# A change to a kernel

A Trainium2 kernel in Tile. Each change is traced through the code before it is run; then its result is given, and at the end why.

## The inputs

The reference program's inputs, by name, type and shape:

~~~text
L0_attn_x: float32 [8, 512, 128]
L0_attn_time_maa_x: float32 [1, 1, 128]
L0_attn_time_maa: float32 [4, 1, 1, 128]
L0_attn_time_maa_w1: float32 [128, 128]
L0_attn_time_maa_w2: float32 [4, 128, 32]
L0_attn_time_decay: float32 [1, 1, 128]
L0_attn_time_decay_w1: float32 [64, 128]
L0_attn_time_decay_w2: float32 [128, 64]
L0_attn_time_aaaaa: float32 [1, 1, 128]
L0_attn_time_aaa_w1: float32 [16, 128]
L0_attn_time_aaa_w2: float32 [128, 16]
L0_attn_time_kkk_w1: float32 [16, 128]
L0_attn_time_kkk_w2: float32 [128, 16]
L0_attn_gate_w1: float32 [128, 128]
L0_attn_gate_w2: float32 [128, 128]
L0_attn_time_misc_a: float32 [1, 1, 128]
L0_attn_ma_w1: float32 [16, 128]
L0_attn_ma_w2: float32 [128, 16]
L0_attn_time_misc_k: float32 [1, 1, 128]
L0_attn_mk_w1: float32 [16, 128]
L0_attn_mk_w2: float32 [128, 16]
L0_attn_receptance: float32 [128, 128]
L0_attn_key_w: float32 [128, 128]
L0_attn_value: float32 [128, 128]
L0_attn_output: float32 [128, 128]
L0_attn_ln_w: float32 [128]
L0_attn_ln_b: float32 [128]
L0_attn_time_faaaa: float32 [128]
L0_ffn_Wr: float32 [48, 128]
L0_ffn_W1: float32 [48, 4, 128, 128]
L0_ffn_b1: float32 [48, 4, 128]
L0_ffn_W2: float32 [48, 4, 128, 32]
L0_ffn_b2: float32 [48, 4, 32]
L1_attn_Wq: float32 [256, 128]
L1_attn_Wk: float32 [256, 128]
L1_attn_Wv: float32 [128, 128]
L1_attn_Wo: float32 [128, 128]
L1_ffn_Wg: float32 [128, 8]
L1_ffn_W1: float32 [8, 128, 512]
L1_ffn_b1: float32 [8, 512]
L1_ffn_W2: float32 [8, 512, 128]
L1_ffn_b2: float32 [8, 128]
L2_attn_qkv_w: float32 [128, 384]
L2_attn_qkv_b: float32 [384]
L2_attn_out_w: float32 [128, 128]
L2_attn_out_b: float32 [128]
L2_attn_g_attn: float32 [128]
L2_attn_b_attn: float32 [128]
L2_attn_g1: float32 [128]
L2_attn_b1: float32 [128]
L2_attn_g2: float32 [128]
L2_attn_b2: float32 [128]
L2_attn_w_ctx: float32 [128, 128]
L2_attn_w_x: float32 [128, 128]
L2_attn_b_inl: float32 [128]
L2_attn_ff_w1: float32 [128, 512]
L2_attn_ff_b1: float32 [512]
L2_attn_ff_w2: float32 [512, 128]
L2_attn_ff_b2: float32 [128]
L2_ffn_w1_w: float32 [512, 128]
L2_ffn_w1_s: float32 [512]
L2_ffn_w2_w: float32 [512, 128]
L2_ffn_w2_s: float32 [512]
L2_ffn_h1_w: float32 [512, 512]
L2_ffn_h1_s: float32 [512]
L2_ffn_h2_w: float32 [512, 512]
L2_ffn_h2_s: float32 [512]
L2_ffn_w3_w: float32 [128, 512]
L2_ffn_w3_s: float32 [128]
L3_attn_W_in: float32 [128, 812]
L3_attn_W_out: float32 [256, 128]
L3_attn_dt_bias: float32 [4]
L3_attn_B_bias: float32 [4, 128]
L3_attn_C_bias: float32 [4, 128]
L3_attn_B_norm_w: float32 [128]
L3_attn_C_norm_w: float32 [128]
L3_attn_D: float32 [4]
L3_ffn_Wq: float32 [128, 128]
L3_ffn_Wk: float32 [128, 128]
L3_ffn_Wv: float32 [128, 128]
L3_ffn_Wo: float32 [128, 128]
L3_ffn_Wff: float32 [128, 128]
~~~

## The kernel

This version passes the check below. Parts that the changes do not touch are left out, as marked.

~~~python
from contextlib import ExitStack, contextmanager
from itertools import chain
import numpy as np
import concourse.bass as bass
import concourse.tile as tile
from concourse import mybir
from concourse.masks import make_identity
F32 = mybir.dt.float32
BF16 = mybir.dt.bfloat16
I32 = mybir.dt.int32
U32 = mybir.dt.uint32
AF = mybir.ActivationFunctionType
ALU = mybir.AluOpType
AX = mybir.AxisListType
PSUM = bass.MemoryType.PSUM
DRAM = bass.MemoryType.DRAM
P = 128
B = 8
T = 512
C = 128
N = B * T
NT = N // P
JT = T // P
H = 16
LAG = 2
# ... lines 26 to 31 left out
        self.parts, self.at, self.n = [], {}, 0
    def add(self, name, a, row=0):
        assert a.ndim == 2 and row + a.shape[0] <= P
        self.parts.append((a, row, self.n))
        self.at[name] = (row, a.shape[0], self.n, a.shape[1])
# ... lines 37 to 44 left out
        self.t, self.at = tile_, at
# ... lines 46 to 52 left out
def bc(ap, axis, n):
    a = ap.unsqueeze(axis)
    shape = list(a.shape)
    shape[axis] = n
    return a.to_broadcast(shape)
class Kern:
    def __init__(self, ctx, tc):
        self.ctx, self.tc, self.nc = ctx, tc, tc.nc
        nc = self.nc
        self.pers = ctx.enter_context(tc.tile_pool(name="pers", bufs=1))
        self.ps = None
        self.dram = ctx.enter_context(tc.tile_pool(name="dram", bufs=1, space=DRAM))
        self.ident = self.pers.tile([P, P], F32, name="ident")
# ... lines 66 to 70 left out
    def banks(self, name, **bufs):
        with self.tc.tile_pool(name=name, bufs=1, space=PSUM) as pool:
            old, self.ps = self.ps, (pool, bufs)
            yield
            self.ps = old
    def psum(self, tag, shape):
        pool, bufs = self.ps
        return pool.tile(list(shape), F32, tag=tag, name=tag, bufs=bufs[tag])
    def pa(self, shape=(P, 512)):
        return self.psum("pa", shape)
    def pf(self, shape=(P, 512)):
# ... lines 82 to 84 left out
    def evac(self, out, in_):
        self.n_evac += 1
        if self.n_evac % 2:
            self.nc.scalar.copy(out, in_)
        else:
            self.nc.vector.tensor_copy(out, in_)
# ... lines 91 to 98 left out
    def layernorm(self, pool, x, xn, eps, nt=NT, group=16):
        nc = self.nc
        st = pool.tile([P, nt, 6], F32, name="ln_st")
        var, r, mr = (pool.tile([P, nt], F32, name="ln_" + n) for n in ("var", "r", "mr"))
        for g in range(0, nt, group):
            sl = slice(g, g + group)
            for j in range(g, g + group):
                nc.vector.bn_stats(st[:, j, :], x[:, j, :])
            mean = lambda i: st[:, sl, 3 * i + 1]
            dev = lambda i: st[:, sl, 3 * i + 2]
            nc.vector.tensor_tensor(r[:, sl], mean(0), mean(1), ALU.subtract)
            nc.vector.tensor_tensor(r[:, sl], r[:, sl], r[:, sl], ALU.mult)
            nc.vector.tensor_tensor(var[:, sl], dev(0), dev(1), ALU.add)
            nc.vector.scalar_tensor_tensor(var[:, sl], r[:, sl], C / 4.0, var[:, sl], ALU.mult, ALU.add)
            nc.vector.tensor_tensor(mr[:, sl], mean(0), mean(1), ALU.add)
            nc.scalar.activation(r[:, sl], var[:, sl], AF.Sqrt, bias=eps, scale=1.0 / C)
            nc.vector.reciprocal(r[:, sl], r[:, sl])
            nc.vector.scalar_tensor_tensor(mr[:, sl], mr[:, sl], -0.5, r[:, sl], ALU.mult, ALU.mult)
            for j in range(g, g + group):
                w, b = r[:, j : j + 1], mr[:, j : j + 1]
                if j % 8 < 5:
                    nc.vector.tensor_scalar(xn[:, j, :], x[:, j, :], w, b, ALU.mult, ALU.add)
                else:
                    nc.scalar.activation(xn[:, j, :], x[:, j, :], AF.Identity, scale=w, bias=b)
    def to_features(self, src, dst, nt=NT, scale=None, bias=None):
        nc = self.nc
        for g in range(0, nt, 4):
            ps = self.psum("pa" if "pa" in self.ps[1] else "pf", (P, 4, P))
            for i in range(4):
                nc.tensor.transpose(ps[:, i, :], src[:, g + i, :], self.ident)
            out = dst[:, g * P : (g + 4) * P]
            flat = ps.rearrange("p a b -> p (a b)")
            if scale is not None:
                nc.vector.tensor_scalar(out, flat, scale, bias, ALU.mult, ALU.add)
            else:
                self.evac(out, flat)
# ... lines 135 to 157 left out
    def score(self, kT, qT, g, i0, n_heads, c0, m, q0, pu, stop=True):
# ... lines 159 to 163 left out
    def weigh(self, po, va, at_, i0, n_heads, q0, first, last):
        m = T - q0
        for i in range(n_heads):
            o = slice((i0 + i) * 32, (i0 + i) * 32 + 32)
            self.nc.tensor.matmul(
                po[o, q0:], va[:, i, :], at_[:, i, 0:m], start=first, stop=last
            )
    def normalize(self, pool, out, po, count=None, more=None):
        nc = self.nc
        oT = pool.tile([P, T], F32, name="oT_n")
        self.evac(oT, po)
        ps = self.pf((P, JT, P))
# ... lines 176 to 191 left out
        bufs = [pool.tile([P, JT, H, 32], F32, name=f"{name}{i}") for i in range(2)]
# ... lines 193 to 197 left out
    def project(self, pool, src, w, out, bias=None):
        nc = self.nc
        sT = pool.tile([P, JT * P], F32, name="proj_t")
        self.to_features(src, sT, nt=JT)
        ps = self.pf((P, JT, C))
# ... lines 203 to 229 left out
    one = np.zeros((P, 1), np.float32)
    one[96] = 1.0
# ... lines 232 to 242 left out
    one = np.zeros((64, 1), np.float32)
    one[48] = 1.0
# ... lines 245 to 264 left out
def layer0(k, x, A, at):
# ... lines 266 to 269 left out
    with ExitStack() as ctx:
# ... lines 271 to 273 left out
        cn = k.load_consts(cp, A["c0"], at, "c0")
        xT = cp.tile([P, B, T + 1], F32, name="xT0")
# ... lines 276 to 378 left out
        with tc.tile_pool(name="l0a", bufs=2) as tp, tc.tile_pool(name="l0a1", bufs=1) as tp1:
# ... lines 380 to 438 left out
        ep = pool("l0e", 2)
# ... lines 440 to 555 left out
        for jt in range(JT):
# ... lines 557 to 666 left out
    one = np.zeros((4, 2, 16, 2), np.float32)
# ... lines 668 to 680 left out
def choose1(k, cn, xT, idx, gate):
    nc, tc = k.nc, k.tc
    M = E1 * NT
    with tc.tile_pool(name="ch", bufs=1) as pool, tc.tile_pool(name="ch2", bufs=2) as pool2:
        tl = lambda name, shape, dt=F32: pool.tile([P, *shape], dt, name=name)
        ps = k.pa((P, NT, E1))
# ... lines 687 to 726 left out
        ps = k.pa()
# ... lines 728 to 777 left out
            slots = pool2.tile([P, P], F32, name="slots")
# ... lines 779 to 785 left out
class Layer1:
    def __init__(self, k, cp, x, A, at):
# ... lines 788 to 791 left out
        self.cn = k.load_consts(cp, A["c1"], at, "c1")
        self.xT = cp.tile([P, N], F32, name="xT1")
        self.s = cp.tile([P, NT, C], F32, name="s1")
        self.idx = cp.tile([P, E1, 8], I32, name="idx1")
        self.gate = cp.tile([P, E1, 8], F32, name="gate1")
        self.va2 = [cp.tile([P, JT, H * 9 + 23], F32, name=f"va1{i}") for i in range(2)]
# ... lines 798 to 804 left out
        with tc.tile_pool(name="l1a", bufs=2) as tp, tc.tile_pool(name="l1a1", bufs=1) as tp1:
# ... lines 806 to 818 left out
    def choice_and_experts(self):
        k, nc, cn, A = self.k, self.k.nc, self.cn, self.A
# ... lines 821 to 823 left out
        with k.tc.tile_pool(name="l1w", bufs=2) as wp, k.tc.tile_pool(name="l1e", bufs=2) as ep:
# ... lines 825 to 875 left out
    def begin(self, b):
        k, nc, cn, qp, xT = self.k, self.k.nc, self.cn, self.qp, self.xT
        q = self.q[b] = {}
        tk = slice(b * T, (b + 1) * T)
        q["qT"] = qp.tile([P, 4, T], F32, name="qT1")
        q["kT"] = qp.tile([P, 2, T], F32, name="kT1")
        for t in range(2):
            ts = slice(t * P, (t + 1) * P)
            ps = k.pa()
            nc.tensor.matmul(ps, cn["Wk"][:, ts], xT[:, tk], start=True, stop=True)
            k.evac(q["kT"][:, t, :], ps)
            yield
            ps = k.pa()
            nc.tensor.matmul(ps, cn["Wq"][:, ts], xT[:, tk], start=True, stop=True)
            for v in range(2):
                own = cn["own"][:, v : v + 1]
                if v:
                    nc.vector.tensor_scalar(q["qT"][:, 2 * t + v, :], ps, own, None, ALU.mult)
                else:
                    nc.scalar.activation(q["qT"][:, 2 * t + v, :], ps, AF.Copy, scale=own)
            yield
        V = qp.tile([P, JT, C], F32, name="V1", bufs=1)
        ps = k.pa((P, JT, C))
        for j in range(JT):
            t0 = (b * JT + j) * P
            nc.tensor.matmul(ps[:, j, :], xT[:, t0 : t0 + P], cn["Wv"], start=True, stop=True)
        nc.vector.tensor_copy(V, ps)
        nc.gpsimd.tensor_copy(
            self.by_head(self.va2[b % 2])[:, :, :, 0:8], V.rearrange("p j (h d) -> p j h d", d=8)
        )
        yield
        ps = k.pa((P, JT, C))
        nc.tensor.matmul(ps, k.half_causal, V, start=True, stop=False)
        for j in range(JT - 1):
            nc.tensor.matmul(
                ps[:, j + 1 :, :], k.half, bc(V[:, j, :], 1, JT - 1 - j), start=False, stop=(j == JT - 2)
            )
        q["hb"] = qp.tile([P, JT, C], F32, name="hb1")
        k.evac(q["hb"], ps)
        q["yb"] = self.yp.tile([P, JT, C], F32, name="yb1")
        yield
# ... lines 917 to 921 left out
        for i, pu in pairs:
# ... lines 923 to 928 left out
        for i, pu in pairs:
# ... lines 930 to 940 left out
        va = self.va2[b % 2]
        if kc == 0:
            q["po"] = k.pf()
        po = q["po"]
# ... lines 945 to 951 left out
            q["oT"] = self.yp.tile([P, T], F32, name="oT1")
            k.evac(q["oT"], po)
    def group(self, b, g):
        k, nc, cn, yp, q = self.k, self.k.nc, self.cn, self.yp, self.q[b]
        oT = q["oT"]
        ps = k.pa((P, JT, P))
# ... lines 958 to 960 left out
        of = lambda a: a.rearrange("p t (a i v d) -> p t a i v d", a=2, i=4, v=2)[:, :, g // 2, :, g % 2, :]
# ... lines 962 to 973 left out
        ps = k.pa((P, JT, C))
# ... lines 975 to 978 left out
def layer1(k, x, A, at):
    nc, tc = k.nc, k.tc
    with ExitStack() as ctx:
        ctx.enter_context(k.banks("l1p", pu=2, pf=1, pa=3))
        pool = lambda name, bufs=1: ctx.enter_context(tc.tile_pool(name=name, bufs=bufs))
        L = Layer1(k, pool("l1c"), x, A, at)
        work = ExitStack()
        L.pools(lambda name, bufs: work.enter_context(tc.tile_pool(name=name, bufs=bufs)))
        work.enter_context(tc.manual_schedule(engines={mybir.EngineType.PE}))
        units = [(b, g, kc) for b in range(B) for g in range(4) for kc in range(JT)]
        for _ in L.begin(0):
            pass
        side = L.choice_and_experts()
        held = {}
        front = back = iter(())
        for u in range(len(units) + LAG):
            if u < len(units):
                b, g, kc = units[u]
# ... lines 997 to 1007 left out
        for _ in chain(back, side):
# ... lines 1009 to 1017 left out
def pack2(i):
# ... lines 1019 to 1024 left out
    one = np.zeros((4, 32, 2), np.float32)
    for v in range(2):
        one[:, v * 8 : v * 8 + 8, v] = 1.0
    one = one.reshape(P, 2)
# ... lines 1029 to 1055 left out
class BySequence:
    def layernorm(self, x, xn):
        nc = self.k.nc
        s1 = self.sp2.tile([P, JT], F32, name="s1")
        nc.vector.tensor_reduce(s1, x, AX.X, ALU.add)
        nc.vector.tensor_scalar(s1, s1, 1.0 / C, None, ALU.mult)
        nc.vector.tensor_tensor(xn, x, bc(s1, 2, C), ALU.subtract)
        r, v = self.rms(xn, JT, 1e-5)
        nc.vector.tensor_tensor(xn, xn, bc(r, 2, C), ALU.mult)
        return r, v
    def power(self, v):
        r = self.sp2.tile(list(v.shape), F32, name="rs")
        self.k.nc.gpsimd.tensor_tensor(r, v, self.k.minus_half.to_broadcast(list(v.shape)), ALU.pow)
        return r
    def rms(self, x, n, eps, floor=False):
        nc = self.k.nc
        sq = self.tp.tile([P, n, C], F32, name="sq", bufs=1)
        nc.scalar.activation(sq, x, AF.Square)
        ss = self.sp2.tile([P, n], F32, name="ss")
        nc.vector.tensor_reduce(ss, sq, AX.X, ALU.add)
        if floor:
            nc.vector.tensor_scalar(ss, ss, eps * eps, None, ALU.max)
        else:
            nc.vector.tensor_scalar(ss, ss, 1.0 / C, eps, ALU.mult, ALU.add)
        return self.power(ss), ss
class Layer2(BySequence):
    def __init__(self, k, ctx, x, A, at):
# ... lines 1083 to 1086 left out
        self.cn = cn = k.load_consts(cp, A["c2"], at[0], "c2")
# ... lines 1088 to 1097 left out
        self.va2 = [cp.tile([P, JT, H * 9 + 23], F32, name=f"va2{i}") for i in range(2)]
# ... lines 1099 to 1104 left out
        self.sp2 = pool("p", 2)
        self.tp = pool("t", 2)
        self.ep = pool("e", LAG + 2)
# ... lines 1108 to 1111 left out
    def begin(self, b):
        k, nc, cn, tp = self.k, self.k.nc, self.cn, self.tp
        q = self.q[b] = {}
        bt = slice(b * JT, (b + 1) * JT)
        xn = q["xn"] = tp.tile([P, JT, C], F32, name="xn2", bufs=3)
# ... lines 1117 to 1126 left out
        q["xT"] = tp.tile([P, T], F32, name="xT2", bufs=1)
# ... lines 1128 to 1130 left out
        k.to_features(h, xa, nt=JT, scale=cn["g_attn"], bias=cn["b_attn"])
        nc.gpsimd.tensor_tensor(xn, xn, bc(cn["out_b"], 1, JT), ALU.add)
        yield
        q["qT"] = tp.tile([P, 4, T], F32, name="qT2")
        q["kT"] = tp.tile([P, 2, T], F32, name="kT2")
# ... lines 1136 to 1146 left out
                    nc.vector.tensor_scalar(q["qT"][:, g, :], ps, own, bq, ALU.mult, ALU.add)
# ... lines 1148 to 1150 left out
        ps = k.pa((P, JT, C))
# ... lines 1152 to 1159 left out
    def ffn(self, b):
        k, nc, fn, tp = self.k, self.k.nc, self.fn, self.tp
# ... lines 1162 to 1164 left out
        for o in range(4):
# ... lines 1166 to 1169 left out
            th = tp.tile([P, T], F32, name="th2")
# ... lines 1171 to 1174 left out
        for n in ("h1", "h2"):
            src, hA = hA, hid()
# ... lines 1177 to 1184 left out
        ps = k.pa((P, JT, C))
# ... lines 1186 to 1193 left out
    def strip_scores(self, a, b, g, c0, m, q0, pu, i0, stop=True):
# ... lines 1195 to 1197 left out
    def maxima(self, b, g, qt):
        k, nc, q = self.k, self.k.nc, self.q[b]
        qT, kT = q["qT"][:, g, :], q["kT"][:, g // 2, :]
        m = (qt + 1) * P
        pairs = [(i, k.pu(2)) for i in (0, 2)]
        for i, pu in pairs:
            self.strip_scores(qT, kT, g, qt * P, m, 0, pu, i, stop=False)
        for i, pu in pairs:
            for w in range(2):
                nc.tensor.matmul(pu[:, w, qt * P : m], k.ident_b, k.neg_b, start=False, stop=True)
        for i, pu in pairs:
            top = self.mpad[g % 2][:, qt, :].rearrange("p (i c) -> p i c", c=32)
            nc.vector.tensor_reduce(top[:, i : i + 2, 16], pu[:, :, 0:m], AX.X, ALU.max)
    def put_maxima(self, b, g):
        k, nc, qT = self.k, self.k.nc, self.q[b]["qT"][:, g, :]
        ps = k.pa((P, JT, P))
# ... lines 1214 to 1221 left out
        for i, pu in pairs:
            self.strip_scores(q["kT"][:, g // 2, :], q["qT"][:, g, :], g, kc * P, m, kc * P, pu, i)
        for i, pu in pairs:
# ... lines 1225 to 1227 left out
    def sums(self, b, g, kc, at_):
        k, nc, cn, tp, q = self.k, self.k.nc, self.cn, self.tp, self.q[b]
        va = self.va2[b % 2]
        if kc == 0:
            q["po"] = k.pf()
        po = q["po"]
        heads = [8 * (g // 2) + 2 * i + g % 2 for i in range(4)]
# ... lines 1235 to 1239 left out
        if kc == JT - 1:
            q["oT"] = tp.tile([P, T], F32, name="oT2")
            k.evac(q["oT"], po)
    def group(self, b, g):
        k, nc, cn, tp, q = self.k, self.k.nc, self.cn, self.tp, self.q[b]
        oT = q["oT"]
        ps = k.pa((P, JT, P))
# ... lines 1247 to 1259 left out
        ps = k.pa((P, JT, C))
        for j in range(JT):
            nc.tensor.matmul(ps[:, j, :], sT[:, j * P : (j + 1) * P], cn["out_w"], start=True, stop=True)
        nc.vector.tensor_tensor(q["xn"], q["xn"], ps, ALU.add)
        ps = k.pa()
        nc.tensor.matmul(ps, cn["out_w"], sT, start=True, stop=True)
        q["ctx"] = tp.tile([P, T], F32, name="ctx2")
        nc.scalar.activation(q["ctx"], ps, AF.Identity, bias=self.out_bc, scale=100.0)
        yield
    def rest(self, b):
        k, nc, cn, tp, q = self.k, self.k.nc, self.cn, self.tp, self.q.pop(b)
        xn = q["xn"]
        h = tp.tile([P, JT, C], F32, name="hr2", bufs=1)
        X = [tp.tile([P, T], F32, name=f"X2_{i}") for i in range(2)]
# ... lines 1274 to 1276 left out
        k.to_features(h, X[0], nt=JT, scale=self.g1[:, 0:1], bias=self.g1[:, 1:2])
# ... lines 1278 to 1292 left out
        ps = k.pa((P, JT, P))
# ... lines 1294 to 1296 left out
        self.layernorm(xn, h)
        yield
        yield
        k.to_features(h, hT, nt=JT, scale=cn["g2"], bias=cn["b2"])
        nc.gpsimd.tensor_tensor(xn, xn, bc(cn["ff_b2"], 1, JT), ALU.add)
        yield
        hid = tp.tile([P, 4, T], F32, name="hid2", bufs=3)
        for o in range(4):
            ps = k.pa()
            nc.tensor.matmul(ps, cn["ff_w1"][:, o * P : (o + 1) * P], hT, start=True, stop=True)
            nc.scalar.activation(hid[:, o, :], ps, AF.Gelu, bias=cn["ff_b1"][:, o : o + 1])
        yield
        ps = k.pa((P, JT, C))
# ... lines 1310 to 1315 left out
        nc.vector.tensor_tensor(xn, xn, ps, ALU.add)
        f = q["f"]
        th = tp.tile([P, JT, C], F32, name="th2")
        nc.scalar.activation(th, f, AF.Tanh, scale=0.5)
        nc.vector.scalar_tensor_tensor(th, th, 1.0, f, ALU.add, ALU.mult)
        nc.vector.scalar_tensor_tensor(th, th, 0.5, xn, ALU.mult, ALU.mult)
        x = self.x[:, b * JT : (b + 1) * JT, :]
        nc.gpsimd.tensor_tensor(x, x, th, ALU.add)
        yield
def layer2(k, x, A, at):
    with ExitStack() as ctx:
        ctx.enter_context(k.banks("l2p", pu=2, pf=1, pa=3))
        L = Layer2(k, ctx, x, A, at)
        units = [(b, g, kc) for b in range(B) for g in range(4) for kc in range(JT)]
        held = {}
        ctx.enter_context(k.tc.manual_schedule(engines={mybir.EngineType.PE}))
        for _ in L.begin(0):
            pass
        AHEAD = JT + 1
        for u in range(AHEAD):
            L.maxima(*units[u])
        for _ in L.ffn(0):
            pass
        L.put_maxima(0, 0)
        U = 4 * JT
        front = back = iter(())
        for u in range(len(units) + LAG):
            b, n = divmod(u, U)
            if u < len(units):
                held[u] = L.weights(*units[u])
            next(back, None)
            if n == 1 and b + 1 < B:
                front = chain(L.begin(b + 1), L.ffn(b + 1))
            if u % JT == JT - 1 and u + 1 < len(units):
                L.put_maxima(*units[u + 1][0:2])
            next(front, None)
            if u + AHEAD < len(units):
                L.maxima(*units[u + AHEAD])
            next(back if u % 2 else front, None)
            if u >= LAG:
                wb, g, kc = units[u - LAG]
                L.sums(wb, g, kc, held.pop(u - LAG))
                if kc == JT - 1:
                    back = chain(L.group(wb, g), back)
                    if g == 3:
                        back = chain(back, L.rest(wb))
        for _ in back:
            pass
HM, HP = 4, 64
NA = 32
# ... lines 1366 to 1368 left out
def pack3(i):
# ... lines 1370 to 1372 left out
    p.add("zx", w[:, 0:512])
# ... lines 1374 to 1377 left out
    p.add("W_out", g("W_out").reshape(2, P, C).transpose(1, 0, 2).reshape(P, 2 * C))
# ... lines 1379 to 1382 left out
    p.add("kq", rows(np.concatenate([g("B_bias").ravel(), g("C_bias").ravel()])))
    p.add("kqT", np.concatenate([g("B_bias").reshape(HM, C), g("C_bias").reshape(HM, C)]).T)
# ... lines 1385 to 1396 left out
    return (p.at, q.at), {"c3": p.array(), "f3": q.array()}
def softplus(nc, pool, x):
    shape = list(x.shape)
    tl = lambda name: pool.tile(shape, F32, name=name)
# ... lines 1401 to 1414 stand in the diff
class Layer3:
    def __init__(self, k, ctx, x, A, at, out):
        self.k, self.x, self.out = k, x, out
        nc, tc = k.nc, k.tc
        self.pool = lambda name, bufs=1: ctx.enter_context(tc.tile_pool(name="l3" + name, bufs=bufs))
        cp = self.pool("c")
        self.cn = k.load_consts(cp, A["c3"], at[0], "c3")
        self.fn = k.load_consts(cp, A["f3"], at[1], "f3")
        cn = self.cn
        u = cp.tile([P, 2 * HM], F32, name="meet3")
        nc.vector.tensor_scalar(u[:, 0:HM], cn["kqT"][:, HM:], cn["nwT"][:, 0:1], None, ALU.mult)
        nc.vector.tensor_scalar(u[:, HM:], cn["kqT"][:, 0:HM], cn["nwT"][:, 1:2], None, ALU.mult)
        self.wm = cp.tile([P, 2 * HM], F32, name="wm3")
        ps = k.pa()
# ... lines 1429 to 1431 left out
        kq = cn["kq"].rearrange("p (a h n) -> p a h n", a=2, h=HM)
        prod = cp.tile([P, HM, C], F32, name="bb3")
        nc.vector.tensor_tensor(prod, kq[:, 0], kq[:, 1], ALU.mult)
        self.bb = cp.tile([P, HM], F32, name="bbs3")
        nc.vector.tensor_reduce(self.bb, prod, AX.X, ALU.add)
        self.own = cp.tile([P, 4], F32, name="own3")
        nc.vector.tensor_scalar(self.own, self.fn["own"], float(C) ** -0.5, None, ALU.mult)
        self.va2 = [cp.tile([P, JT, C + 24], F32, name=f"va3{i}") for i in range(2)]
        for t in self.va2:
            nc.gpsimd.memset(t, 0.0)
        self.sp2 = self.pool("p", 2)
        self.tp = self.pool("t", 2)
        self.ap = self.pool("a", 1)
# ... lines 1445 to 1481 stand in the diff
        q["V"] = tp.tile([P, JT, C], F32, name="V3")
# ... lines 1483 to 1488 stand in the diff
            if v % 2:
# ... lines 1490 to 1504 stand in the diff
        xT = q["xT"]
        flat = lambda a: a.rearrange("p a b -> p (a b)")
        sm = lambda name, *shape: self.sp2.tile([P, *shape], F32, name=name)
        par = sm("par3", JT, NPAR + 4 + 2 * HM)
        raw = ap.tile([P, JT, 2, C], F32, name="raw3")
        for jt in range(JT):
            o = slice(jt * P, (jt + 1) * P)
            ps = k.pa()
            nc.tensor.matmul(ps[:, 0 : 256 + NPAR], xT[:, o], cn["bcp"], start=True, stop=True)
            c0 = 256 + NPAR
            nc.tensor.matmul(ps[:, c0 + 4 : c0 + 4 + 2 * HM], xT[:, o], self.wm, start=True, stop=True)
# ... lines 1516 to 1535 stand in the diff
        nc.vector.tensor_scalar(a, a, 1e-4, -1.0, ALU.max, ALU.mult)
        v = {n: sm(n + "3", JT, HM) for n in ("adt", "c", "d", "ell", "ein", "eout", "eall", "coef")}
        nc.vector.tensor_tensor(v["adt"], a, dt, ALU.mult)
# ... lines 1539 to 1554 stand in the diff
        for jt in range(JT):
            for w in range(2):
# ... lines 1557 to 1569 stand in the diff
        nc.vector.tensor_tensor(kqd, meet[:, :, 0, :], meet[:, :, 1, :], ALU.add)
        nc.vector.tensor_tensor(kqd, kqd, bc(dot, 2, HM), ALU.add)
# ... lines 1572 to 1578 stand in the diff
        for j in range(JT - 1):
            nc.tensor.matmul(
                ps[:, j + 1 :, :], k.ones, bc(src[:, j, :], 1, JT - 1 - j), start=False, stop=(j == JT - 2)
            )
        theta = ps.rearrange("p a b -> p (a b)")
        n = ap.tile([P, W], F32, name="turns3")
        nc.vector.tensor_scalar(n, theta, 1.0 / (2.0 * np.pi), ROUND, ALU.mult, ALU.add)
# ... lines 1586 to 1591 stand in the diff
        nc.vector.tensor_scalar(t, t, lim, -lim, ALU.min, ALU.max)
        sin, cos = (tp.tile([P, JT, HM, NA], F32, name=nm) for nm in ("sin3", "cos3"))
        of = lambda a: a.rearrange("p j h n -> p (j h n)")
# ... lines 1595 to 1648 stand in the diff
        nc.vector.tensor_tensor(E, E, ps, ALU.mult)
        state = q["state"]
        if jt < JT - 1:
            ph = k.pa((P, HM, HP))
            for h in range(HM):
                nc.tensor.matmul(ph[:, h, :], kq[:, 0, h, :], xe[:, h, :], start=True, stop=True)
            new = tl("state3", HM, HP)
            if state is None:
                nc.vector.tensor_copy(new, ph)
            else:
# ... lines 1659 to 1679 stand in the diff
        for w in range(2):
# ... lines 1681 to 1695 stand in the diff
        for i in range(4):
            c0 = (4 * i + g) * 8
            nc.tensor.matmul(
# ... lines 1699 to 1718 stand in the diff
        ps = k.pa((P, JT, C))
        for qt in range(JT):
            for g in range(4):
                nc.tensor.matmul(
                    ps[:, qt, :], q["oT"][:, g, qt * P : (qt + 1) * P], fn["Wo"][:, g * C : (g + 1) * C],
# ... lines 1724 to 1732 stand in the diff
            for w in range(2):
                nc.tensor.matmul(
                    ps[:, jt, :], q["yT"][:, w, jt, :], cn["W_out"][:, w * C : (w + 1) * C],
# ... lines 1736 to 1806 stand in the diff
    k.eps_gn = k.eps_tile(64 * 0.00064, "eps_gn")
    k.less_half = k.eps_tile(-0.5, "less_half")
    k.rsqrt2 = k.eps_tile(0.5**0.5, "rsqrt2")
    k.minus_half = k.eps_tile(-0.5, "minus_half")
# ... lines 1811 to 1813 left out
    k.causal(k.half_causal, src=k.half)
# ... lines 1815 to 1825 left out
    nc.vector.tensor_copy(k.ident_b, k.ident)
# ... lines 1827 to 1836 left out
    k.causal(k.upto, src=k.ones)
    k.above = k.pers.tile([P, P], F32, name="above")
# ... lines 1839 to 1843 left out
def blocks(tc, out, A, ats):
    with ExitStack() as ctx:
        k = Kern(ctx, tc)
# ... lines 1847 to 1849 left out
        for layer, at in zip(LAYERS, ats):
            layer(k, x, A, at)
def kernel(**inputs):
# ... lines 1853 to 1856 left out
    def give(name, a):
        a = np.ascontiguousarray(a)
        arrays[f"in_{name}_dram"] = a
        A[name] = nc.dram_tensor(
            f"in_{name}_dram", a.shape, mybir.dt.from_np(a.dtype), kind="ExternalInput"
        ).ap()
    give("x", np.asarray(inputs["L0_attn_x"]).reshape(N, C))
    for pack in PACKS:
        at, big = pack(inputs)
        ats.append(at)
# ... lines 1867 to 1872 left out
    return r.results[0]["out_0_dram"].reshape(B, T, C)
~~~

## The check

Each version is built for the chip and then run in the instruction-level simulator with its race detector on. The run must end, and the outputs must be finite and agree with the reference within bounds. A version can fail by a data race, a semaphore race, a deadlock, NaN or inf, wrong values, a read of memory that it has not written, or a refusal by the build. The simulator fills memory that was never written with NaN and refuses most reads of bytes that still belong to an earlier tile. Tile gives a tile its slot at its first write; tiles of one tag take their slots in the order in which the code first writes them, while other ready work may be reordered; a deadlock over slots is found when the kernel is built.

## Change 1, to the kernel above

~~~diff
--- before.py
+++ after.py
@@ -1401,14 +1401,16 @@
     e, z, q, p = tl("sp_e"), tl("sp_z"), tl("sp_q"), tl("sp_p")
     nc.scalar.activation(e, x, AF.Abs)
     nc.scalar.activation(e, e, AF.Exp, scale=-1.0)
-    yield
+    yield 0.3
     nc.vector.tensor_scalar(z, e, 2.0, None, ALU.add)
     nc.vector.reciprocal(z, z)
     nc.vector.tensor_tensor(z, z, e, ALU.mult)
     nc.vector.tensor_tensor(q, z, z, ALU.mult)
     nc.vector.tensor_scalar(p, q, 1.0 / 17, None, ALU.mult)
+    yield 1.1
     for n in range(15, 1, -2):
         nc.vector.scalar_tensor_tensor(p, p, 1.0 / n, q, ALU.add, ALU.mult)
+    yield 1.4
     nc.vector.scalar_tensor_tensor(p, p, 1.0, z, ALU.add, ALU.mult)
     nc.vector.tensor_scalar(x, x, 0.0, None, ALU.max)
     nc.vector.scalar_tensor_tensor(x, p, 2.0, x, ALU.mult, ALU.add)
@@ -1445,37 +1447,47 @@
         self.mp = self.pool("m", 2)
         self.ep = self.pool("e", LAG + 2)
         self.q = {}
-    def layernorm(self, x, xn):
-        k, nc = self.k, self.k.nc
-        s1 = self.sp2.tile([P, JT], F32, name="s1")
-        nc.vector.tensor_reduce(s1, x, AX.X, ALU.add)
-        nc.vector.tensor_scalar(s1, s1, 1.0 / C, None, ALU.mult)
-        nc.vector.tensor_tensor(xn, x, bc(s1, 2, C), ALU.subtract)
-        r = self.rms(xn, JT, 1e-5)
-        nc.vector.tensor_tensor(xn, xn, bc(r, 2, C), ALU.mult)
-    def rms(self, x, n, eps, floor=False):
+    def squares(self, x, n, of):
+        sq = self.tp.tile([P, n, C], F32, name="sq" + of, bufs=1)
+        self.k.nc.scalar.activation(sq, x, AF.Square)
+        return sq
+    def root(self, sq, n, eps, of, floor=False):
         nc = self.k.nc
-        sq = self.tp.tile([P, n, C], F32, name="sq", bufs=1)
-        nc.scalar.activation(sq, x, AF.Square)
-        ss = self.sp2.tile([P, n], F32, name="ss")
+        ss = self.sp2.tile([P, n], F32, name="ss" + of)
         nc.vector.tensor_reduce(ss, sq, AX.X, ALU.add)
         if floor:
             nc.vector.tensor_scalar(ss, ss, eps * eps, None, ALU.max)
         else:
             nc.vector.tensor_scalar(ss, ss, 1.0 / C, eps, ALU.mult, ALU.add)
-        r = self.sp2.tile([P, n], F32, name="rs")
+        r = self.sp2.tile([P, n], F32, name="rs" + of)
         nc.gpsimd.tensor_tensor(r, ss, self.k.minus_half.to_broadcast([P, n]), ALU.pow)
         return r
+    def turned(self, src, dst, copy):
+        k = self.k
+        ps = k.pa((P, JT, P))
+        for i in range(JT):
+            k.nc.tensor.transpose(ps[:, i, :], src[:, i, :], k.ident)
+        copy(dst, ps.rearrange("p a b -> p (a b)"))
     def begin(self, b):
         k, nc, cn, fn, tp = self.k, self.k.nc, self.cn, self.fn, self.tp
-        bt = slice(b * JT, (b + 1) * JT)
+        x = self.x[:, b * JT : (b + 1) * JT, :]
         xn = tp.tile([P, JT, C], F32, name="xn3", bufs=1)
-        self.layernorm(self.x[:, bt, :], xn)
-        yield
+        s1 = self.sp2.tile([P, JT], F32, name="s1")
+        nc.vector.tensor_reduce(s1, x, AX.X, ALU.add)
+        nc.vector.tensor_scalar(s1, s1, 1.0 / C, None, ALU.mult)
+        nc.vector.tensor_tensor(xn, x, bc(s1, 2, C), ALU.subtract)
+        sq = self.squares(xn, JT, "_b")
+        yield 1.6
+        r = self.root(sq, JT, 1e-5, "_b")
+        yield 0.9
+        nc.vector.tensor_tensor(xn, xn, bc(r, 2, C), ALU.mult)
+        yield 0.7
+        yield 0.0
         xT = tp.tile([P, T + 1], F32, name="xT3")
         nc.gpsimd.memset(xT[:, T:], 0.0)
-        k.to_features(xn, xT, nt=JT)
-        yield
+        self.turned(xn, xT[:, 0:T], nc.scalar.copy)
+        yield 0.0
+        yield 0.0
         q = self.q[b] = {"xT": xT}
         q["qT"] = tp.tile([P, 4, T], F32, name="qT3")
         q["kT"] = tp.tile([P, T], F32, name="kT3")
@@ -1483,6 +1495,7 @@
         ps = k.pa()
         nc.tensor.matmul(ps, fn["Wk"], xT[:, 0:T], start=True, stop=True)
         nc.scalar.copy(q["kT"], ps)
+        yield 0.0
         ps = k.pa()
         nc.tensor.matmul(ps, fn["Wq"], xT[:, 0:T], start=True, stop=True)
         for v in range(4):
@@ -1490,15 +1503,15 @@
                 nc.vector.tensor_scalar(q["qT"][:, v, :], ps, self.own[:, v : v + 1], None, ALU.mult)
             else:
                 nc.scalar.activation(q["qT"][:, v, :], ps, AF.Copy, scale=self.own[:, v : v + 1])
-        yield
+        yield 1.5
         ps = k.pa((P, JT, C))
         for jt in range(JT):
             nc.tensor.matmul(ps[:, jt, :], xT[:, jt * P : (jt + 1) * P], fn["Wv"], start=True, stop=True)
-        k.evac(q["V"], ps)
+        nc.scalar.copy(q["V"], ps)
         q["oT"] = tp.tile([P, 4, T], F32, name="oT3", bufs=1)
         q["held"], q["po"] = {}, {}
-        yield
         q["ready"] = True
+        yield 0.0
         yield from self.parameters(q)
     def parameters(self, q):
         k, nc, cn, tp, ap = self.k, self.k.nc, self.cn, self.tp, self.ap
@@ -1516,20 +1529,19 @@
             nc.tensor.matmul(ps[:, c0 : c0 + 4], xT[:, jt * P + 1 : (jt + 1) * P + 1], cn["trap"], start=True, stop=True)
             nc.scalar.copy(raw[:, jt].rearrange("p a n -> p (a n)"), ps[:, 0:256])
             nc.vector.tensor_copy(par[:, jt, :], ps[:, 256 : c0 + 4 + 2 * HM])
-            if jt % 2:
-                yield
-        r = self.rms(raw.rearrange("p j a n -> p (j a) n"), 2 * JT, 1e-5)
+            yield 0.25
         beta = sm("beta3", 2, JT, HM)
         nc.scalar.activation(beta[:, 0], par[:, :, 8:12], AF.Tanh, scale=0.5)
         nc.scalar.activation(beta[:, 1], par[:, :, NPAR : NPAR + 4], AF.Tanh, scale=0.5)
-        nc.vector.tensor_scalar(beta[:, 0], beta[:, 0], 0.5, 0.5, ALU.mult, ALU.add)
-        nc.vector.tensor_scalar(beta[:, 1], beta[:, 1], -0.5, 0.5, ALU.mult, ALU.add)
+        sq = self.squares(raw.rearrange("p j a n -> p (j a) n"), 2 * JT, "_p")
         sp = sm("sp3", 2, JT, HM)
         dt, a = sp[:, 0], sp[:, 1]
         nc.vector.tensor_tensor(dt, par[:, :, 0:4], bc(cn["dt_bias"], 1, JT), ALU.add)
         nc.vector.tensor_copy(a, par[:, :, 4:8])
         yield from softplus(nc, self.sp2, sp.rearrange("p a b c -> p (a b c)"))
-        yield
+        yield 0.5
+        nc.vector.tensor_scalar(beta[:, 0], beta[:, 0], 0.5, 0.5, ALU.mult, ALU.add)
+        nc.vector.tensor_scalar(beta[:, 1], beta[:, 1], -0.5, 0.5, ALU.mult, ALU.add)
         ad = ap.tile([P, JT, HM, NA], F32, name="ad3")
         nc.vector.tensor_tensor(ad, bc(par[:, :, 12:44], 2, HM), bc(dt, 3, NA), ALU.mult)
         src = ad.rearrange("p j h n -> p j (h n)")
@@ -1539,16 +1551,17 @@
         nc.vector.tensor_tensor(v["d"], dt, beta[:, 0], ALU.mult)
         nc.vector.tensor_tensor(v["coef"], dt, beta[:, 1], ALU.mult)
         nc.vector.tensor_tensor(v["c"], v["coef"], v["d"], ALU.add)
-        yield
-        yield
+        yield 1.6
+        r = self.root(sq, 2 * JT, 1e-5, "_p")
+        yield 1.4
         ps = k.pa((P, 3, JT * HM))
         for n, tri in enumerate((k.upto, k.above, k.ones)):
             nc.tensor.matmul(ps[:, n, :], tri, flat(v["adt"]), start=True, stop=True)
         for n, name in enumerate(("ein", "eout", "eall")):
             nc.scalar.activation(flat(v[name]), ps[:, n, :], AF.Exp)
         nc.vector.tensor_scalar(flat(v["ell"]), ps[:, 0, :], -1.0, None, ALU.mult)
+        yield 0.2
         nc.vector.tensor_tensor(v["eout"], v["eout"], v["c"], ALU.mult)
-        yield
         rv = r.rearrange("p (j a) -> p j a", a=2)
         BC = tp.tile([P, JT, 2, C], F32, name="BC3")
         nw = cn["nw"].rearrange("p (a n) -> p a n", n=C)
@@ -1557,13 +1570,13 @@
                 nc.vector.scalar_tensor_tensor(
                     BC[:, jt, w, :], raw[:, jt, w, :], rv[:, jt, w : w + 1], nw[:, w, :], ALU.mult, ALU.mult
                 )
-            if jt == 1:
-                yield
-        yield
+            if jt % 2:
+                yield 1.4
         prod = ap.tile([P, JT, C], F32, name="prod3")
         nc.vector.tensor_tensor(prod, BC[:, :, 0, :], BC[:, :, 1, :], ALU.mult)
         dot = sm("dot3", JT)
         nc.vector.tensor_reduce(dot, prod, AX.X, ALU.add)
+        yield 1.4
         meet = par[:, :, NPAR + 4 :].rearrange("p j (a h) -> p j a h", a=2)
         nc.vector.tensor_tensor(meet, meet, bc(rv, 3, HM), ALU.mult)
         kqd = sm("kqd3", JT, HM)
@@ -1572,7 +1585,7 @@
         nc.vector.tensor_tensor(kqd, kqd, bc(self.bb, 1, JT), ALU.add)
         nc.vector.tensor_tensor(v["coef"], v["coef"], kqd, ALU.mult)
         nc.vector.tensor_tensor(v["coef"], bc(cn["D"], 1, JT), v["coef"], ALU.subtract)
-        yield
+        yield 1.1
         W = JT * HM * NA
         ps = k.pa((P, JT, HM * NA))
         nc.tensor.matmul(ps, k.upto, src, start=True, stop=False)
@@ -1586,6 +1599,7 @@
         nc.vector.tensor_scalar(n, n, -ROUND, None, ALU.add)
         t = ap.tile([P, W], F32, name="angle3")
         nc.vector.scalar_tensor_tensor(t, n, -TWO_PI[0], theta, ALU.mult, ALU.add)
+        yield 2.0
         for part in TWO_PI[1:]:
             nc.vector.scalar_tensor_tensor(t, n, -part, t, ALU.mult, ALU.add)
         lim = 3.1415925
@@ -1595,54 +1609,61 @@
         nc.scalar.activation(of(sin), t, AF.Sin)
         nc.scalar.activation(n, t, AF.Sin, scale=0.5)
         nc.scalar.activation(n, n, AF.Square)
+        yield 2.0
         nc.vector.tensor_scalar(of(cos), n, -2.0, 1.0, ALU.mult, ALU.add)
         q.update(v=v, BC=BC, sin=sin, cos=cos, state=None)
+        yield 0.4
     def mixer(self, b, jt):
         k, nc, cn, mp, q = self.k, self.k.nc, self.cn, self.mp, self.q[b]
         v, xT = q["v"], q["xT"]
         tl = lambda name, *shape: mp.tile([P, *shape], F32, name=name)
+        one = lambda name, *shape: mp.tile([P, *shape], F32, name=name, bufs=1)
         ps = k.pa()
         nc.tensor.matmul(ps, xT[:, jt * P : (jt + 1) * P], cn["zx"], start=True, stop=True)
         z = tl("z3", 256)
         nc.scalar.activation(z, ps[:, 0:256], AF.Tanh, scale=0.5)
-        nc.vector.scalar_tensor_tensor(z, z, 1.0, ps[:, 0:256], ALU.add, ALU.mult)
-        xv = tl("xv3", HM, HP)
-        nc.scalar.copy(xv.rearrange("p h d -> p (h d)"), ps[:, 256:512])
-        kq = tl("kq3", 2, HM, C)
+        zx = tl("zx3", 512)
+        nc.scalar.copy(zx, ps)
+        xv = zx[:, 256:].rearrange("p (h d) -> p h d", d=HP)
+        kq = one("kq3", 2, HM, C)
         bias = cn["kq"].rearrange("p (a h n) -> p a h n", a=2, h=HM)
         nc.gpsimd.tensor_tensor(kq, bc(q["BC"][:, jt], 2, HM), bias, ALU.add)
+        yield 0.0
+        nc.vector.scalar_tensor_tensor(z, z, 1.0, zx[:, 0:256], ALU.add, ALU.mult)
         sn, cs = (bc(q[n][:, jt], 1, 2) for n in ("sin", "cos"))
         x1, x2 = kq[:, :, :, 0:NA], kq[:, :, :, NA : 2 * NA]
-        t = [tl(f"rope{i}", 2, HM, NA) for i in range(4)]
+        t = [one(f"rope{i}", 2, HM, NA) for i in range(4)]
         for i, (a, r) in enumerate(((x1, cs), (x2, sn), (x1, sn), (x2, cs))):
             nc.vector.tensor_tensor(t[i], a, r, ALU.mult)
+        yield 1.9
         nc.vector.tensor_tensor(x1, t[0], t[1], ALU.subtract)
         nc.vector.tensor_tensor(x2, t[2], t[3], ALU.add)
-        yield
+        yield 0.8
         ps = k.pa((P, HM, P))
         for h in range(HM):
             nc.tensor.matmul(
                 ps[:, h, :], v["adt"][:, jt, h : h + 1].to_broadcast([P, P]), k.upto, start=True, stop=True
             )
-        E = tl("E3", HM, P)
+        E = one("E3", HM, P)
         for h in range(HM):
             nc.scalar.activation(E[:, h, :], ps[:, h, :], AF.Exp, bias=v["ell"][:, jt, h : h + 1])
         k.causal(E, HM)
-        xc = tl("xc3", HM, HP)
+        xc = one("xc3", HM, HP)
         nc.gpsimd.tensor_tensor(xc, xv, bc(v["c"][:, jt, :], 2, HP), ALU.mult)
         y = tl("y3", HM, HP)
         nc.gpsimd.tensor_tensor(y, xv, bc(v["coef"][:, jt, :], 2, HP), ALU.mult)
         if jt < JT - 1:
-            xe = tl("xe3", HM, HP)
+            xe = one("xe3", HM, HP)
             nc.gpsimd.tensor_tensor(xe, xv, bc(v["eout"][:, jt, :], 2, HP), ALU.mult)
-        yield
-        kqT = tl("kqT3", 2, HM, C)
+        yield 0.0
+        kqT = one("kqT3", 2, HM, C)
         for w in range(2):
             ps = k.pa((P, HM, P))
             for h in range(HM):
                 nc.tensor.transpose(ps[:, h, :], kq[:, w, h, :], k.ident)
-            k.evac(kqT[:, w], ps)
-            yield
+            (nc.vector.tensor_copy if w else nc.scalar.copy)(kqT[:, w], ps)
+            yield 0.7 * w
+        yield 0.0
         ps = k.pa((P, HM, P))
         for h in range(HM):
             nc.tensor.matmul(ps[:, h, :], kqT[:, 0, h, :], kqT[:, 1, h, :], start=True, stop=True)
@@ -1659,21 +1680,23 @@
                 nc.vector.tensor_tensor(new, state, bc(v["eall"][:, jt, :], 2, HP), ALU.mult)
                 nc.vector.tensor_tensor(new, new, ph, ALU.add)
             q["state"] = new
-        yield
+        yield 1.5
+        yield 0.0
         py = k.pa((P, 2, HM, HP))
+        for h in range(HM):
+            nc.tensor.matmul(py[:, 0, h, :], E[:, h, :], xc[:, h, :], start=True, stop=True)
         if state is not None:
             for h in range(HM):
                 nc.tensor.matmul(py[:, 1, h, :], kqT[:, 1, h, :], state[:, h, :], start=True, stop=True)
-        for h in range(HM):
-            nc.tensor.matmul(py[:, 0, h, :], E[:, h, :], xc[:, h, :], start=True, stop=True)
         nc.vector.tensor_tensor(y, y, py[:, 0], ALU.add)
         if state is not None:
-            inter = tl("inter3", HM, HP)
+            inter = one("inter3", HM, HP)
             nc.vector.tensor_tensor(inter, py[:, 1], bc(v["ein"][:, jt, :], 2, HP), ALU.mult)
             nc.vector.tensor_tensor(y, y, inter, ALU.add)
         yf = y.rearrange("p h d -> p (h d)")
         nc.vector.tensor_tensor(yf, yf, z, ALU.mult)
-        yield
+        yield 1.7
+        yield 0.0
         if jt == 0:
             q["yT"] = self.tp.tile([P, 2, JT, P], F32, name="yT3", bufs=1)
         ps = k.pa((P, 2, P))
@@ -1681,15 +1704,37 @@
             nc.tensor.transpose(ps[:, w, :], yf[:, w * P : (w + 1) * P], k.ident)
         nc.scalar.copy(q["yT"][:, :, jt, :], ps)
         q["mixed"] = jt
-        yield
+        yield 0.0
+    def scores(self, b, u):
+        k, nc, q = self.k, self.k.nc, self.q[b]
+        g, kc = divmod(u, JT)
+        E = self.ep.tile([P, 4, T], F32, name="at3")
+        sm, nm = (self.ep.tile([P, 4], F32, name=n) for n in ("sm3", "nm3"))
+        q["held"][u] = E, sm
+        pus = [k.psum("pu", (P, T)) for _ in range(4)]
+        for n, pu in enumerate(pus):
+            r = slice(n * 32, n * 32 + 32)
+            nc.tensor.matmul(pu, q["kT"][r, kc * P : (kc + 1) * P], q["qT"][r, g, :], start=True, stop=True)
+        for n, pu in enumerate(pus):
+            nc.vector.tensor_reduce(nm[:, n : n + 1], pu, AX.X, ALU.max, negate=True)
+        for n, pu in enumerate(pus):
+            w = slice(n, n + 1)
+            nc.scalar.activation(E[:, n, :], pu, AF.Exp, bias=nm[:, w], accum_out=sm[:, w])
+            if n == 1:
+                yield
+    def scale(self, b, u):
+        k, nc, q = self.k, self.k.nc, self.q[b]
+        g, kc = divmod(u, JT)
+        va = self.va2[b % 2]
+        _, sm = q["held"][u]
+        heads = lambda a: a.rearrange("p (i v d) -> p i v d", v=4, d=8)[:, :, g, :]
+        nc.vector.reciprocal(sm, sm)
+        nc.gpsimd.tensor_tensor(heads(va[:, kc, 0:C]), heads(q["V"][:, kc, :]), bc(sm, 2, 8), ALU.mult)
     def weigh(self, b, u):
         k, nc, q = self.k, self.k.nc, self.q[b]
         g, kc = divmod(u, JT)
         va = self.va2[b % 2]
-        E, sm = q["held"].pop(u)
-        heads = lambda a: a.rearrange("p (i v d) -> p i v d", v=4, d=8)[:, :, g, :]
-        nc.vector.reciprocal(sm, sm)
-        nc.gpsimd.tensor_tensor(heads(va[:, kc, 0:C]), heads(q["V"][:, kc, :]), bc(sm, 2, 8), ALU.mult)
+        E, _ = q["held"].pop(u)
         if kc == 0:
             q["po"][g] = k.pf()
         po = q["po"][g]
@@ -1699,20 +1744,7 @@
                 po[i * 32 : i * 32 + 32, :], va[:, kc, c0 : c0 + 32], E[:, i, :], start=(kc == 0), stop=(kc == JT - 1)
             )
         if kc == JT - 1:
-            k.evac(q["oT"][:, g, :], q["po"].pop(g))
-    def scores(self, b, u):
-        k, nc, q = self.k, self.k.nc, self.q[b]
-        g, kc = divmod(u, JT)
-        E, sm, nm = (self.ep.tile([P, 4, n] if n > 1 else [P, 4], F32, name=nm) for n, nm in ((T, "at3"), (1, "sm3"), (1, "nm3")))
-        q["held"][u] = E, sm
-        pus = [k.psum("pu", (P, T)) for _ in range(4)]
-        for n, pu in enumerate(pus):
-            r = slice(n * 32, n * 32 + 32)
-            nc.tensor.matmul(pu, q["kT"][r, kc * P : (kc + 1) * P], q["qT"][r, g, :], start=True, stop=True)
-        for n, pu in enumerate(pus):
-            w = slice(n, n + 1)
-            nc.vector.tensor_reduce(nm[:, w], pu, AX.X, ALU.max, negate=True)
-            nc.scalar.activation(E[:, n, :], pu, AF.Exp, bias=nm[:, w], accum_out=sm[:, w])
+            nc.scalar.copy(q["oT"][:, g, :], q["po"].pop(g))
     def end(self, b):
         k, nc, cn, fn, tp, q = self.k, self.k.nc, self.cn, self.fn, self.tp, self.q.pop(b)
         z = tp.tile([P, JT, C], F32, name="zo3", bufs=1)
@@ -1724,9 +1756,14 @@
                     start=(g == 0), stop=(g == 3),
                 )
         nc.scalar.copy(z, ps)
-        yield
+        sq = self.squares(z, JT, "_e")
+        yield 0.0
+        r = self.root(sq, JT, 1e-12, "_e", floor=True)
+        yield 0.9
+        nc.vector.tensor_tensor(z, z, bc(r, 2, C), ALU.mult)
+        yield 0.7
         while q.get("mixed") != JT - 1:
-            yield
+            yield 0.0
         s = tp.tile([P, JT, C], F32, name="s3", bufs=1)
         ps = k.pa((P, JT, C))
         for jt in range(JT):
@@ -1736,71 +1773,82 @@
                     start=(w == 0), stop=(w == 1),
                 )
         nc.scalar.copy(s, ps)
-        r = self.rms(z, JT, 1e-12, floor=True)
-        nc.vector.tensor_tensor(z, z, bc(r, 2, C), ALU.mult)
-        yield
-        yield
+        yield 0.0
         zT = tp.tile([P, T], F32, name="zT3", bufs=1)
-        k.to_features(z, zT, nt=JT)
-        yield
+        self.turned(z, zT, nc.scalar.copy)
+        yield 0.0
+        yield 0.0
         f = tp.tile([P, JT, C], F32, name="f3", bufs=1)
         ps = k.pa((P, JT, C))
         for jt in range(JT):
             nc.tensor.matmul(ps[:, jt, :], zT[:, jt * P : (jt + 1) * P], fn["Wff"], start=True, stop=True)
         nc.scalar.copy(f, ps)
-        r = self.rms(f, JT, 1e-12, floor=True)
+        sq = self.squares(f, JT, "_e")
+        yield 0.0
+        r = self.root(sq, JT, 1e-12, "_e", floor=True)
+        yield 0.9
         nc.vector.tensor_tensor(f, f, bc(r, 2, C), ALU.mult)
+        yield 0.7
         nc.scalar.activation(f, f, AF.Gelu)
         th = tp.tile([P, JT, C], F32, name="th3", bufs=1)
         nc.scalar.activation(th, f, AF.Tanh, scale=0.5)
+        yield 0.0
         nc.vector.scalar_tensor_tensor(th, th, 1.0, f, ALU.add, ALU.mult)
         nc.vector.scalar_tensor_tensor(th, th, 0.25, s, ALU.mult, ALU.mult)
         bt = slice(b * JT, (b + 1) * JT)
         nc.vector.tensor_tensor(th, th, self.x[:, bt, :], ALU.add)
         nc.sync.dma_start(self.out.rearrange("(j p) c -> p j c", p=P)[:, bt, :], th)
-        yield
+        yield 2.1
 def layer3(k, x, A, at):
     with ExitStack() as ctx:
-        ctx.enter_context(k.banks("l3p", pu=5, pf=1, pa=2))
+        ctx.enter_context(k.banks("l3p", pu=4, pf=1, pa=3))
         L = Layer3(k, ctx, x, A, at, k.out)
-        ctx.enter_context(k.tc.manual_schedule(engines={mybir.EngineType.PE}))
+        E = mybir.EngineType
+        ctx.enter_context(k.tc.manual_schedule(engines={E.PE, E.DVE, E.Activation, E.Pool}))
         U = 4 * JT
-        AHEAD = 300
-        EARLY, EVERY = 10, 3
-        at = lambda b, jt: max(b * U + jt * JT - 1, EARLY + EVERY * (b * JT + jt))
-        work = {}
-        def plan(n, make):
-            work.setdefault(n, []).append(make)
-        for b in range(B):
-            if b:
-                read = at(b - 2, JT - 1) + 1 if b > 1 else 0
-                plan(max((b - 1) * U, at(b, 0) - U, read), lambda b=b: L.begin(b))
-            for jt in range(JT):
-                plan(at(b, jt), lambda b=b, jt=jt: L.mixer(b, jt))
-            plan(max((b + 1) * U + LAG, at(b, JT - 1) + 1), lambda b=b: L.end(b))
-        running = [L.begin(0)]
+        SHARE = 1.75
+        EARLY, EVERY = 9, 3
+        at = lambda b, jt: max(b * U + jt * JT - 2, EARLY + EVERY * (b * JT + jt))
+        mixers, begins, ends = [], [L.begin(0)], []
         while not L.q or "ready" not in L.q[0]:
-            next(running[0])
+            next(begins[0])
+        credit = 0.0
+        def fill():
+            nonlocal credit
+            credit = min(credit, SHARE) + SHARE
+            for works in (mixers, ends, begins):
+                for w in list(works):
+                    if works is mixers or credit > 0.0:
+                        cost = next(w, None)
+                        if cost is None:
+                            works.remove(w)
+                        else:
+                            credit -= cost
         for n in range(B * U + LAG + 1):
-            running.extend(make() for make in work.get(n, ()))
-            todo = list(running)
-            def step(share):
-                for w in todo[:share]:
-                    if next(w, False) is False:
-                        running.remove(w)
-                del todo[:share]
-            if n < B * U:
-                with k.tc.high_priority(offset=AHEAD):
-                    L.scores(*divmod(n, U))
-                step((len(todo) + 1) // 2)
+            for b in range(B):
+                for jt in range(JT):
+                    if n == at(b, jt):
+                        for w in begins if "cos" not in L.q[b] else ():
+                            for _ in w:
+                                pass
+                            begins.remove(w)
+                            break
+                        mixers.append(L.mixer(b, jt))
+                if b and n == max((b - 1) * U, at(b - 2, JT - 1) + 4 if b > 1 else 0):
+                    begins.append(L.begin(b))
+                if n == max((b + 1) * U + LAG, at(b, JT - 1) + 1):
+                    ends.append(L.end(b))
+            scores = L.scores(*divmod(n, U)) if n < B * U else iter(())
+            next(scores, None)
+            fill()
+            next(scores, None)
             if LAG <= n < B * U + LAG:
-                with k.tc.high_priority(offset=AHEAD):
-                    L.weigh(*divmod(n - LAG, U))
-            step(len(todo))
-        while running:
-            for w in list(running):
-                if next(w, False) is False:
-                    running.remove(w)
+                L.weigh(*divmod(n - LAG, U))
+            if 1 <= n <= B * U:
+                L.scale(*divmod(n - 1, U))
+            fill()
+        while mixers or ends:
+            fill()
 def setup(k):
     nc = k.nc
     k.eps5 = k.eps_tile(1e-5, "eps5")
~~~

### Trace

1. The diff, hunk by hunk.
- `softplus`: yields now carry costs, and two yields are added.
- `layernorm`/`rms` become `squares`, `root` and `turned`; tag `sq` splits into `sq_b`, `sq_e`, `sq_p`, and `ss`/`rs` split likewise.
- `begin`: more yields; `scalar.copy` replaces `evac`.
- `parameters`: same arithmetic, with `root` later and costs on the yields.
- `mixer`: `zx3` replaces `xv3`; `kq3`, `rope*`, `E3`, `xc3`, `xe3`, `kqT3`, `inter3` go to `bufs=1`; the two `py` groups swap.
- `scores`/`scale`/`weigh`: split apart; maxima come before exps.
- `end`: more yields; the read of `yT` moves behind more of them.
- `layer3`: banks `pu=4, pf=1, pa=3`; manual order on PE, DVE, Activation and Pool; a credit scheduler `fill`.

2. Banks: 4 + 1 + 3 = 8 tiles of 128 x 512 fp32, one 2 KiB bank each. The Trainium skill's PSUM page gives 8 banks per partition. It fits.

3. SBUF: the `sq` tags go from 4 KiB (n = 8) to 2 + 4 + 2 = 8 KiB. `zx3` costs 2 KiB x 2 where `xv3` cost 1 KiB x 2. `kq3` and `kqT3` are 4 KiB each and lose a buffer, and the ropes lose buffers too. The net is a reduction.

4. New operands. `zx` is written by `nc.scalar.copy(zx, ps)` before `xv` is read by Pool, and it lies in SBUF, so Pool never reads PSUM. `z` reads `zx[:, 0:256]` after the first yield, from written bytes. The `sm` reciprocal in `scale(n - 1)` follows all four `accum_out` writes, made in iteration n-1. `weigh(n - 2)` follows `scale(n - 2)`, called in iteration n-1. These close.

5. Mixer segments, numbered by the yield that ends them: 1 (0.0) zx and kq; 2 (1.9) ropes; 3 (0.8); 4 (0.0) E, xc, y, xe; 5 (0.0) and 6 (0.7) transposes; 7 (0.0) empty; 8 (1.5) E product and state; 9 (0.0) empty; 10 (1.7) `py`; 11 (0.0) empty; 12 (0.0) the `yT` copy. `fill` runs twice per n and always steps mixers, so a mixer started at n0 does segment 12 in the second fill of n0+5.

6. Does `kq3` with one buffer lock up? With i = 4b + jt, starts are 3 apart up to i = 11. The younger segment 1 then comes one fill before the older segment 8, which reads `kq[:, 0, h, :]`. Pool waits on that PE read. The older segment 8 needs only Pool results issued before the blocked write. The intervening `weigh` uses a `scale` from the previous iteration. A `root` queued behind is consumed one fill later at the earliest, after the older segment 8, since mixers step first. No cycle here. `E3`, `xc3`: younger segment 4 meets older segment 10 in the same fill, older first. `kqT3` and the ropes have more room.

7. `yT3` has `bufs=1` and is first written by `nc.scalar.copy(q["yT"][:, :, jt, :], ps)` at jt = 0. Its last reads are the `W_out` matmuls in `end`. Can batch b+1 write before `end(b)` has read? In `end` the segments are: 1 z (0.0), 2 root (0.9), 3 product (0.7), then the `mixed` loop, then 4 the matmuls reading `yT`.

8. First trip: `at(1, 0)` = max(14, 21) = 21, so the copy is in n = 26, second fill. `end(0)` starts at max(18, 19) = 19 and waits for `mixed`, set by the mixer started at 18 in the second fill of 23. Mixer starts 3 apart cost at most 1.9 + 1.5 = 3.4 in a fill, and credit returns in between. Taking credit 1.75 before n = 18 and begin(1) done, running the credits forward gives 1.4 at the second fill of 23, so segment 4 runs there. This trip closes. For b = 1, the copy is at 33 + 5 = 38 and `end(1)` starts at 34, which leaves room.

9. Middle trip, b = 2 and 3: `at(3, 0)` = max(46, 45) = 46, so the copy to `yT(3)` is in n = 51, second fill. `at(2, 3)` = max(42, 42) = 42, so `end(2)` starts at max(50, 43) = 50. Unhindered, its four segments fall in 50a, 50b, 51a, 51b; the read would share a fill with the copy, behind it, because `for works in (mixers, ends, begins)` takes mixers first.

10. Is `end(2)` unhindered? `credit = min(credit, SHARE) + SHARE` is at most 3.5. In 50b the mixer from 46 does segment 10 (1.7) and the mixer from 50 does segment 2 (1.9): 3.6. Credit is at most -0.1, and `credit > 0.0` refuses `end`. So segment 2 can run no earlier than 51a, segment 3 no earlier than 51b, and the reading segment 4 no earlier than 52a. This holds whatever credit came before.

11. Queue orders under `manual_schedule(engines={E.PE, E.DVE, E.Activation, E.Pool})`. In 51b: PE transposes into pa tile T1; Activation copies T1 to `yT(3)`, which must wait for the slot of `yT(2)`. Then the mixer started at 50 does segment 4: pa tile T2, read by Activation `Exp` behind that copy. In 52: four score matmuls into `pu`, whose earlier exps all precede the blocked copy. In 52a: the mixer from 50 does segment 5, pa tile T3, evacuated with w = 0 by `nc.scalar.copy`, again behind the copy.

12. Then, at the earliest, `end(2)` segment 4 asks for `ps = k.pa((P, JT, C))`, a fourth pa tile with `pa=3`. T1, T2 and T3 can be freed only by Activation instructions at or behind the `yT(3)` copy. That copy waits for the matmuls into the fourth tile, which are the readers of `yT(2)`. Could the matmuls share an already free bank? No: three live tiles hold all three slots. Could Activation run past the copy? Its order is fixed, and the Trainium skill's PSUM page makes the ScalarE queue strict FIFO. The cycle is closed. A later turn for `end` only puts more work in front.

13. Remaining places: `state3` with two buffers alternates with its old reader one or two mixers back, so it has room. `begin(2)` starts at 22 and needs nine small steps before scores at 32; `begin(3)` starts at 34, well before the lookup of `L.q[3]` at 46. No earlier refusal appears.

14. Weighing: arithmetic, space and operand legality closed. The cycle `yT(3)` copy, `yT(2)` readers, fourth pa tile follows from fixed orders and a bound of 3.5 against 3.6, so it does not depend on timing. The forecast is a deadlock over slots, found when the kernel is built.

Verdict before the run: it deadlocks (chance of passing: 6 in 100).

### Result

The version deadlocked.

~~~text
DeadlockException: Deadlock detected!
Tile raw3_18189 (needed by I-18194, InstTensorCopy from kernel.py::1530) is waiting for a slot of tag 'raw3' (without tag= or offset=, a tile's tag is its name) of pool 'l3a' (bufs=1); all of that tag's slots are held by raw3_17973.
Tile pa_18242 (needed by I-18243, InstMatmult from kernel.py::1526) is waiting for a slot of tag 'pa' (without tag= or offset=, a tile's tag is its name) of pool 'l3p' (bufs=3); all of that tag's slots are held by pa_18190, pa_18213, pa_18221.
If the tiles on a line above must be live at the same time, raise bufs= for their tag or give some of them another tag.
  line 1918, in kernel: with tile.TileContext(nc) as tc:
~~~

## Trying a fix

`begin(0)` and `begin(1)` advance together from n = 0. From zero credit, `fill` grants both every step through the tenth fill, 4b. `begin(1)` then reaches `parameters`; its `scalar.copy` (line 1530) needs `raw3_18189`, while `raw3_17973` belongs to batch 0, whose `BC` products come in steps 12 and 13.

Activation stops there. `pa_18190` waits on that copy, `pa_18213` on batch 0's `Exp`s behind it, `pa_18221` on batch 1's next copy; `pa_18242` is refused. DVE waits at batch 1's `tensor_copy` (line 1531), before `BC`. The new yields, concurrent stepping and fixed orders set this off.

Batch 1 needs its own `raw3` slot; delaying it would change the overlap. Trace steps 9 to 12 give the same slip at `yT3`, n = 51, so it needs two slots too.

~~~diff
--- before.py
+++ after.py
@@ -1520,5 +1520,5 @@
         sm = lambda name, *shape: self.sp2.tile([P, *shape], F32, name=name)
         par = sm("par3", JT, NPAR + 4 + 2 * HM)
-        raw = ap.tile([P, JT, 2, C], F32, name="raw3")
+        raw = ap.tile([P, JT, 2, C], F32, name="raw3", bufs=2)
         for jt in range(JT):
             o = slice(jt * P, (jt + 1) * P)
@@ -1699,5 +1699,5 @@
         yield 0.0
         if jt == 0:
-            q["yT"] = self.tp.tile([P, 2, JT, P], F32, name="yT3", bufs=1)
+            q["yT"] = self.tp.tile([P, 2, JT, P], F32, name="yT3", bufs=2)
         ps = k.pa((P, 2, P))
         for w in range(2):
~~~

Both copies get a free slot, so Activation moves on and the `pa` tiles drain. `ad3` and `sq_p` are read before batch 1 writes them, nine steps behind. Each added buffer costs 4 KiB per partition, 8 KiB together; the change freed about 15 KiB in the mixer and spent about 4 KiB on `sq`, so it should fit. The remaining risk is a third order cycle, chiefly around single-buffered `kq3`, or a fault in left-out lines. Chance of passing: 83 in 100.

The patched version passed the check.

The run confirms that the version builds and passes with both added slots; it was not run on a chip. The patch cures the fault: batch 1's copy no longer waits for batch 0's reads, and no overlap is given up. The price is 8 KiB per partition of SBUF. The `yT3` line is not proven: no run had the `raw3` line alone.

## Why change 1 failed

When queue order is fixed, a tile's first write, while its tag has no free slot, must not be issued ahead of instructions on the same queue that the readers of the tile whose slot it needs depend on, through waits or through the order of their own queues. The rule rests on the deadlock message, with the order from `manual_schedule`.

The kernel before the change fixed only PE order and planned `begin(1)` at n = 6. By count, batch 0's last `raw` read fell at n = 7 and batch 1's first write at n = 10.

On a chip. The build stops while the instructions are being ordered, so no program exists and nothing reaches a chip.

The trace in hindsight. The outcome was reached by a wrong cause: steps 9 to 12 build a `yT3` circle at n = 51, while the build stopped over `raw3`, by hand count at n = 4. Step 13 is false: "No earlier refusal appears"; it looked at `begin(2)` and `begin(3)`, never at `begin(0)` and `begin(1)` stepping together from n = 0. Step 14 rests its forecast on the `yT3` circle, which the message does not name.

The `yT3` arithmetic recounts: 1.7 + 1.9 = 3.6 against 3.5, so the reader comes no earlier than the first fill of 52, after the copy. That second circle was not run by itself: the patched version gives `yT3` a second slot together with `raw3`, so its pass does not settle it. Step 8 rests on assumed credit ("Taking credit 1.75").

To carry over. When a change fixes queue order on several engines and lets generators of two batches step together, list each tag they share whose slots can all be held, and count whether the later batch's first write is issued before the last read of the tile whose slot it needs, starting with the first pair of batches. Where it is, follow that read back: there is a circle if it needs, through waits or queue order, an instruction behind the write on the write's own queue. An early write alone is not a fault: in trace step 6 the younger mixer's `kq3` write is issued before the older mixer's last read, and no circle closes.
